# Phase B: the broadcast load of the softmax reciprocals moves from the scalar queue to the sync queue's load schedule

A Trainium2 kernel in raw Bass, reviewed for correctness before it was run.

## The reference

~~~python
import numpy as np
import jax
import jax.numpy as jnp
def _softmax(x, axis=-1):
    return jax.nn.softmax(x, axis=axis)
def _gelu(x):
    return jax.nn.gelu(x, approximate=True)
def _silu(x):
    return jax.nn.silu(x)
def _sigmoid(x):
    return jax.nn.sigmoid(x)
def _layernorm(x, axis=-1, eps=1e-05):
    m = jnp.mean(x, axis=axis, keepdims=True)
    v = jnp.var(x, axis=axis, keepdims=True)
    return (x - m) / jnp.sqrt(v + eps)
def _scatter_add(tgt, idx, src, axis=0):
    return tgt.at[idx].add(src)
def _segment_sum(src, seg, n):
    return jax.ops.segment_sum(src, seg, n)
kernel_name = 'mk_decoder_postln_d1_seqx_r8_cb9560'
def setup_inputs(seed: int=0):
    np.random.seed(seed)
    _w = jnp.asarray
    def _rec_inputs():
        import jax
        import jax.numpy as jnp
        _rk = jax.random.key(seed)
        x = -0.0003929 + 0.9999 * jax.random.normal(jax.random.fold_in(_rk, 1), (32, 56, 256), jnp.float32)
        _lenS = 56 - jax.random.randint(jax.random.fold_in(_rk, 7), (32,), 0, max(1, 56 // 4) + 1, jnp.int32)
        _lenS2 = 1500 - jax.random.randint(jax.random.fold_in(_rk, 8), (32,), 0, max(1, 1500 // 4) + 1, jnp.int32)
        _ctx_1024P = jax.random.normal(jax.random.fold_in(_rk, 11), (32, 16, 128), jnp.float32)
        _ctx_1024c = jax.random.dirichlet(jax.random.fold_in(_rk, 511), 0.3 * jnp.ones((16,), jnp.float32), (32, 1500))
        _ctx_1024t = jnp.einsum('bsk,bkd->bsd', _ctx_1024c, _ctx_1024P)
        _ctx_1024t = _ctx_1024t * jax.lax.rsqrt(jnp.mean(jnp.square(_ctx_1024t)) + 1e-12) * 0.953939
        ctx_1024 = -0.000494167 + 1.00018 * (_ctx_1024t + 0.3 * jax.random.normal(jax.random.fold_in(_rk, 611), (32, 1500, 128), jnp.float32))
        _validS = jnp.arange(56)[None, :] < _lenS[:, None]
        _validS2 = jnp.arange(1500)[None, :] < _lenS2[:, None]
        _causal = jnp.tril(jnp.ones((56, 56), dtype=bool))
        mask_BxS2_bf1 = jnp.ones((32, 1500), dtype=bool)
        return (x, ctx_1024, mask_BxS2_bf1)
    x, ctx_1024, mask_BxS2_bf1 = _rec_inputs()
    def _L0_attn_setup():
        import jax, jax.numpy as jnp
        import numpy as np
        IN_FEATURES = 256
        HEAD_NUM = 64
        D = IN_FEATURES // HEAD_NUM
        SCALE = float(np.sqrt(D))
        key = jax.random.key(seed)
        ks = jax.random.split(key, 9)
        F = IN_FEATURES
        x = jax.random.normal(ks[0], (4, 128, F), dtype=jnp.float32)
        w = lambda k: jax.random.normal(k, (F, F), dtype=jnp.float32) * 0.02
        b = lambda k: jax.random.normal(k, (F,), dtype=jnp.float32) * 0.01
        return {'x': x, 'Wq': w(ks[1]), 'bq': b(ks[2]), 'Wk': w(ks[3]), 'bk': b(ks[4]), 'Wv': w(ks[5]), 'bv': b(ks[6]), 'Wo': w(ks[7]), 'bo': b(ks[8])}
    _L0_attn_all = _L0_attn_setup()
    _L0_attn_in = {k: v for k, v in _L0_attn_all.items() if k in ('Wq', 'bq', 'Wk', 'bk', 'Wv', 'bv', 'Wo', 'bo')}
    del _L0_attn_all
    def _L0_xattn_setup():
        import jax, jax.numpy as jnp
        import numpy as np
        N_HEADS = 16
        N_KV_HEADS = 8
        HEAD_DIM = 128
        D_TEXT = 256
        D_VISION = 128
        GROUPS = N_HEADS // N_KV_HEADS
        key = jax.random.key(seed)
        ks = jax.random.split(key, 6)
        B, T_text, T_vis = (4, 256, 72)
        text_hidden = jax.random.normal(ks[0], (B, T_text, D_TEXT), dtype=jnp.float32)
        vision_tokens = jax.random.normal(ks[1], (B, T_vis, D_VISION), dtype=jnp.float32)
        vision_mask = jnp.ones((B, T_vis), dtype=bool)
        s = 0.02
        Wq = jax.random.normal(ks[2], (D_TEXT, N_HEADS * HEAD_DIM), dtype=jnp.float32) * s
        Wk = jax.random.normal(ks[3], (D_VISION, N_KV_HEADS * HEAD_DIM), dtype=jnp.float32) * s
        Wv = jax.random.normal(ks[4], (D_VISION, N_KV_HEADS * HEAD_DIM), dtype=jnp.float32) * s
        Wo = jax.random.normal(ks[5], (N_HEADS * HEAD_DIM, D_TEXT), dtype=jnp.float32) * s
        return {'text_hidden': text_hidden, 'vision_tokens': vision_tokens, 'vision_mask': vision_mask, 'Wq': Wq, 'Wk': Wk, 'Wv': Wv, 'Wo': Wo}
    _L0_xattn_all = _L0_xattn_setup()
    _L0_xattn_in = {k: v for k, v in _L0_xattn_all.items() if k in ('Wq', 'Wk', 'Wv', 'Wo')}
    del _L0_xattn_all
    def _L0_ffn_setup():
        import jax, jax.numpy as jnp
        import numpy as np
        E = 8
        TOP_K = 2
        H = 256
        I_MOE = 176
        I_SH = 704
        B, S = (2, 256)
        def _moe_forward(hidden_states, router_weight, gate_up_proj, down_proj, sh_gate_w, sh_up_w, sh_down_w, shared_gate_w):
            b, s, h = hidden_states.shape
            x = hidden_states.reshape(-1, h)
            shared = jnp.einsum('ti,hi->th', jax.nn.silu(x @ sh_gate_w.T) * (x @ sh_up_w.T), sh_down_w)
            logits = x @ router_weight.T
            probs = jax.nn.softmax(logits.astype(jnp.float32), axis=-1)
            top_v, top_i = jax.lax.top_k(probs, TOP_K)
            top_v = top_v / top_v.sum(axis=-1, keepdims=True)
            combine = (jax.nn.one_hot(top_i, E, dtype=top_v.dtype) * top_v[..., None]).sum(axis=1)
            out = jnp.zeros_like(x)
            for e in range(E):
                gu = x @ gate_up_proj[e].T
                gate, up = (gu[:, :I_MOE], gu[:, I_MOE:])
                cur = jax.nn.silu(gate) * up @ down_proj[e].T
                out = out + cur * combine[:, e:e + 1]
            out = out + jax.nn.sigmoid(x @ shared_gate_w.T) * shared
            return out.reshape(b, s, h)
        key = jax.random.key(seed)
        ks = jax.random.split(key, 8)
        scale = 0.02
        return {'hidden_states': jax.random.normal(ks[0], (B, S, H), dtype=jnp.float32), 'router_weight': jax.random.normal(ks[1], (E, H), dtype=jnp.float32) * scale, 'gate_up_proj': jax.random.normal(ks[2], (E, 2 * I_MOE, H), dtype=jnp.float32) * scale, 'down_proj': jax.random.normal(ks[3], (E, H, I_MOE), dtype=jnp.float32) * scale, 'sh_gate_w': jax.random.normal(ks[4], (I_SH, H), dtype=jnp.float32) * scale, 'sh_up_w': jax.random.normal(ks[5], (I_SH, H), dtype=jnp.float32) * scale, 'sh_down_w': jax.random.normal(ks[6], (H, I_SH), dtype=jnp.float32) * scale, 'shared_gate_w': jax.random.normal(ks[7], (1, H), dtype=jnp.float32) * scale}
    _L0_ffn_all = _L0_ffn_setup()
    _L0_ffn_in = {k: v for k, v in _L0_ffn_all.items() if k in ('router_weight', 'gate_up_proj', 'down_proj', 'sh_gate_w', 'sh_up_w', 'sh_down_w', 'shared_gate_w')}
    del _L0_ffn_all
    return {'x': x, 'ctx_1024': ctx_1024, 'mask_BxS2_bf1': mask_BxS2_bf1, 'L0_attn_Wq': _L0_attn_in['Wq'], 'L0_attn_bq': _L0_attn_in['bq'], 'L0_attn_Wk': _L0_attn_in['Wk'], 'L0_attn_bk': _L0_attn_in['bk'], 'L0_attn_Wv': _L0_attn_in['Wv'], 'L0_attn_bv': _L0_attn_in['bv'], 'L0_attn_Wo': _L0_attn_in['Wo'], 'L0_attn_bo': _L0_attn_in['bo'], 'L0_xattn_Wq': _L0_xattn_in['Wq'], 'L0_xattn_Wk': _L0_xattn_in['Wk'], 'L0_xattn_Wv': _L0_xattn_in['Wv'], 'L0_xattn_Wo': _L0_xattn_in['Wo'], 'L0_ffn_router_weight': _L0_ffn_in['router_weight'], 'L0_ffn_gate_up_proj': _L0_ffn_in['gate_up_proj'], 'L0_ffn_down_proj': _L0_ffn_in['down_proj'], 'L0_ffn_sh_gate_w': _L0_ffn_in['sh_gate_w'], 'L0_ffn_sh_up_w': _L0_ffn_in['sh_up_w'], 'L0_ffn_sh_down_w': _L0_ffn_in['sh_down_w'], 'L0_ffn_shared_gate_w': _L0_ffn_in['shared_gate_w']}
def reference(x, ctx_1024, mask_BxS2_bf1, L0_attn_Wq, L0_attn_bq, L0_attn_Wk, L0_attn_bk, L0_attn_Wv, L0_attn_bv, L0_attn_Wo, L0_attn_bo, L0_xattn_Wq, L0_xattn_Wk, L0_xattn_Wv, L0_xattn_Wo, L0_ffn_router_weight, L0_ffn_gate_up_proj, L0_ffn_down_proj, L0_ffn_sh_gate_w, L0_ffn_sh_up_w, L0_ffn_sh_down_w, L0_ffn_shared_gate_w):
    import jax
    import jax.numpy as jnp
    def _L0_attn_ref(x, Wq, bq, Wk, bk, Wv, bv, Wo, bo):
        import jax, jax.numpy as jnp
        import numpy as np
        IN_FEATURES = 256
        HEAD_NUM = 64
        D = IN_FEATURES // HEAD_NUM
        SCALE = float(np.sqrt(D))
        B, S, F = x.shape
        d = D
        h = F // d
        q = x @ Wq + bq
        k = x @ Wk + bk
        v = x @ Wv + bv
        def to_heads(t):
            return t.reshape(B, S, d, h).transpose(0, 2, 1, 3)
        q, k, v = (to_heads(q), to_heads(k), to_heads(v))
        scores = jnp.einsum('bdsh,bdth->bdst', q, k) / SCALE
        weights = jax.nn.softmax(scores, axis=-1)
        feats = jnp.einsum('bdst,bdth->bdsh', weights, v)
        feats = feats.transpose(0, 2, 1, 3).reshape(B, S, F)
        return feats @ Wo + bo
    def _L0_xattn_ref(text_hidden, vision_tokens, vision_mask, Wq, Wk, Wv, Wo):
        import jax, jax.numpy as jnp
        import numpy as np
        N_HEADS = 16
        N_KV_HEADS = 8
        HEAD_DIM = 128
        D_TEXT = 256
        D_VISION = 128
        GROUPS = N_HEADS // N_KV_HEADS
        B, T_text, _ = text_hidden.shape
        T_vis = vision_tokens.shape[1]
        scale = jnp.float32(np.sqrt(HEAD_DIM))
        q = (text_hidden @ Wq).reshape(B, T_text, N_HEADS, HEAD_DIM).transpose(0, 2, 1, 3)
        k = (vision_tokens @ Wk).reshape(B, T_vis, N_KV_HEADS, HEAD_DIM).transpose(0, 2, 1, 3)
        v = (vision_tokens @ Wv).reshape(B, T_vis, N_KV_HEADS, HEAD_DIM).transpose(0, 2, 1, 3)
        k = jnp.repeat(k, GROUPS, axis=1)
        v = jnp.repeat(v, GROUPS, axis=1)
        scores = jnp.einsum('bhtd,bhsd->bhts', q, k) / scale
        mask = vision_mask[:, None, None, :]
        scores = jnp.where(mask, scores, -jnp.inf)
        attn = jax.nn.softmax(scores, axis=-1)
        attn = jnp.nan_to_num(attn, nan=0.0)
        out = jnp.einsum('bhts,bhsd->bhtd', attn, v)
        out = out.transpose(0, 2, 1, 3).reshape(B, T_text, N_HEADS * HEAD_DIM)
        return out @ Wo
    def _L0_ffn_ref(hidden_states, router_weight, gate_up_proj, down_proj, sh_gate_w, sh_up_w, sh_down_w, shared_gate_w):
        import jax, jax.numpy as jnp
        import numpy as np
        E = 8
        TOP_K = 2
        H = 256
        I_MOE = 176
        I_SH = 704
        B, S = (2, 256)
        def _moe_forward(hidden_states, router_weight, gate_up_proj, down_proj, sh_gate_w, sh_up_w, sh_down_w, shared_gate_w):
            b, s, h = hidden_states.shape
            x = hidden_states.reshape(-1, h)
            shared = jnp.einsum('ti,hi->th', jax.nn.silu(x @ sh_gate_w.T) * (x @ sh_up_w.T), sh_down_w)
            logits = x @ router_weight.T
            probs = jax.nn.softmax(logits.astype(jnp.float32), axis=-1)
            top_v, top_i = jax.lax.top_k(probs, TOP_K)
            top_v = top_v / top_v.sum(axis=-1, keepdims=True)
            combine = (jax.nn.one_hot(top_i, E, dtype=top_v.dtype) * top_v[..., None]).sum(axis=1)
            out = jnp.zeros_like(x)
            for e in range(E):
                gu = x @ gate_up_proj[e].T
                gate, up = (gu[:, :I_MOE], gu[:, I_MOE:])
                cur = jax.nn.silu(gate) * up @ down_proj[e].T
                out = out + cur * combine[:, e:e + 1]
            out = out + jax.nn.sigmoid(x @ shared_gate_w.T) * shared
            return out.reshape(b, s, h)
        return _moe_forward(hidden_states, router_weight, gate_up_proj, down_proj, sh_gate_w, sh_up_w, sh_down_w, shared_gate_w)
    x = _layernorm(x + _L0_attn_ref(x, L0_attn_Wq, L0_attn_bq, L0_attn_Wk, L0_attn_bk, L0_attn_Wv, L0_attn_bv, L0_attn_Wo, L0_attn_bo), axis=-1)
    x = _layernorm(x + _L0_xattn_ref(x, ctx_1024, mask_BxS2_bf1, L0_xattn_Wq, L0_xattn_Wk, L0_xattn_Wv, L0_xattn_Wo), axis=-1)
    x = _layernorm(x + _L0_ffn_ref(x, L0_ffn_router_weight, L0_ffn_gate_up_proj, L0_ffn_down_proj, L0_ffn_sh_gate_w, L0_ffn_sh_up_w, L0_ffn_sh_down_w, L0_ffn_shared_gate_w), axis=-1)
    return x
_drawn_inputs = setup_inputs
def setup_inputs(seed=0):
    import zlib
    import numpy as np
    out = dict(_drawn_inputs(seed))
    spreads = {}
    factors = {'L0_attn_Wq': 8.0,
     'L0_attn_bq': 8.0,
     'L0_attn_Wk': 8.0,
     'L0_attn_bk': 8.0,
     'L0_attn_Wv': 3.806,
     'L0_attn_bv': 8.0,
     'L0_attn_Wo': 3.662,
     'L0_attn_bo': 5.883,
     'L0_xattn_Wq': 8.0,
     'L0_xattn_Wk': 8.0,
     'L0_ffn_router_weight': 6.49,
     'L0_ffn_gate_up_proj': 5.668,
     'L0_ffn_down_proj': 5.681,
     'L0_ffn_sh_gate_w': 4.05,
     'L0_ffn_sh_up_w': 3.994,
     'L0_ffn_sh_down_w': 4.012,
     'L0_ffn_shared_gate_w': 8.0}
    for name, (base, spread) in spreads.items():
        noise = np.random.default_rng([zlib.crc32(name.encode()), seed]).standard_normal(out[name].shape)
        drawn = base * np.exp(spread * noise) if base else spread * noise
        out[name] = jnp.asarray(drawn.astype(out[name].dtype))
    for name, factor in factors.items():
        out[name] = (out[name] * factor).astype(out[name].dtype)
    return out
~~~

## The kernel before

This version passed the check below.

Parts that the change does not touch are left out, as marked.

~~~python
from contextlib import ExitStack
import numpy as np
import concourse.bass as bass
from concourse import mybir
ALU = mybir.AluOpType
ACT = mybir.ActivationFunctionType
AX = mybir.AxisListType
F32 = mybir.dt.float32
F32R = mybir.dt.float32r
BF16 = mybir.dt.bfloat16
U8 = mybir.dt.uint8
B, S, F = 32, 56, 256
KC = F // 128
PAIR = 2 * S
NPAIR = B // 2
TILES = 4
BLK = TILES * PAIR
NBLK = NPAIR // TILES
SA_HEADS, SA_D = 4, 64
SA_SCALE = 1.0 / np.sqrt(F // 64)
CTX, CD = 1500, 128
XH, XKV = 16, 8
X_SCALE = 1.0 / np.sqrt(128.0)
CH = 12
CK = CTX // CH
FILLS = 3
FW = CTX // FILLS
ROWS = XH * S
UNITS = (4, 3)
SLOTS = 4
WIDE = UNITS[0] * 128
EXPERTS, I_MOE, I_SH = 8, 176, 704
NR = EXPERTS + 1
IW = EXPERTS * I_MOE + I_SH
IC = -(-IW // 128)
EPS = 1e-5
BIG = 1e30
TOP_MIN = -1e25
RDEN_MAX = 2.0
# ... lines 40 to 56 left out
def phase_a(nc, D, M_hi, M_lo, q_in, cT_in):
    with ExitStack() as ctx:
        def sb(name, shape, dt=F32):
            return ctx.enter_context(nc.sbuf_tensor(name, shape, dt))
        def sem(name):
            return ctx.enter_context(nc.semaphore("a_" + name))
        bank = [ctx.enter_context(nc.psum_tensor(f"a_bank{j}", [128, 512], F32)) for j in range(8)]
# ... lines 64 to 95 left out
        den = sb("a_den", [PAIR, TILES, SA_HEADS])
        rden = sb("a_rden", [PAIR, TILES, SA_HEADS])
        z = sb("a_z", [PAIR, TILES, F])
        y = sb("a_y", [PAIR, TILES, F])
# ... lines 100 to 104 left out
        A_HEADS = [slice(k, k + 4) for k in range(0, XH, 4)]
# ... lines 106 to 124 left out
        LOADS = 8
        FOLDS = XH
        QBANK = 6
        QH = XH // 2
        PARTS = len(q_stored)
        PH = XH // PARTS
# ... lines 131 to 147 left out
        def _(sp):
# ... lines 149 to 153 left out
            sp.dma_start(bqk[:, 1], D["bk"]).then_inc(loaded, 16)
            sp.dma_start(bv[:], D["bv"].partition_broadcast(PAIR)).then_inc(loaded, 16)
            sp.dma_start(bo[:], D["bo"].partition_broadcast(PAIR)).then_inc(loaded, 16)
            sp.dma_start(own_q[:], D["own_q"]).then_inc(loaded, 16)
            sp.dma_start(other_k[:], D["other_k"]).then_inc(loaded, 16)
# ... lines 159 to 165 left out
            def load(i):
                sp.wait_ge(xT_split, 2 * i)
                sp.wait_ge(xb_done, i)
                sp.dma_start(xT[:], D["xT"][:, :, bass.ts(i, BLK)]).then_inc(x_loaded, 16)
                sp.dma_start(x[:], D["x"][:, bass.ts(i, TILES), :]).then_inc(x_loaded, 16)
            def store_y(i):
                for t in range(TILES):
                    sp.wait_ge(y_done, TILES * i + t + 1)
                    sp.dma_start(D["y1"][:, bass.ds(i * TILES + t, 1), :], y[:, t:t + 1]).then_inc(y_stored, 16)
            def store_q(j, parts):
                for part in parts:
                    for k in range(2):
                        sp.wait_ge(q_taken[k], QH * j + PH // 2 * (part + 1))
                    sp.dma_start(D["q"][:, bass.ds(2 * TILES * j, 2 * TILES), part * PH * S:(part + 1) * PH * S],
                                 q_stage[:, :, part * PH:(part + 1) * PH, :].rearrange("p b h q -> p b (h q)")).then_inc(
                                     q_stored[part], 16)
# ... lines 182 to 194 left out
            store_q(NBLK - 1, range(PARTS))
            sp.wait_ge(y_stored, 16 * NPAIR)
            for part in range(PARTS):
                sp.wait_ge(q_stored[part], 16 * NBLK)
# ... lines 199 to 357 left out
        def _(dve):
# ... lines 359 to 371 left out
            def block_dve(i, past):
# ... lines 373 to 391 left out
                for t in range(TILES):
                    dve.wait_ge(e_done, SA_HEADS * (TILES * i + t + 1))
                    dve.reciprocal(rden[:, t, :], den[:, t, :]).then_inc(rden_done, 1)
                    dve.wait_ge(rden_done, TILES * i + t + 1)
                    dve.tensor_tensor(e[:, t], e[:, t], rden[:, t, :].unsqueeze(2).to_broadcast(
                        [PAIR, SA_HEADS, PAIR]), ALU.mult).then_inc(e_normed, 1)
                    if t < 3:
# ... lines 399 to 411 left out
                        dve.wait_ge(p_done, 2 * i + t // 2 + 1)
                    dve.tensor_tensor(z[:, t, :], bank[4 + t // 2][0:PAIR, (t % 2) * F:(t % 2 + 1) * F], xb[:, t, :], ALU.add).then_inc(z_done, 1)
                    dve.wait_ge(z_done, n + 1)
                    norm_stats(dve, z[:, t, :], stats[:, t, :], mv[:, t, :], stat_chain, 2 * n, (loaded, 16)).then_inc(var_done, 1)
                take((11,), (10, 11))
                for t in range(TILES):
                    n = TILES * i + t
                    dve.wait_ge(rstd_done, n + 1)
                    if past and t == 0:
                        dve.wait_ge(y_stored, 16 * TILES * i)
                    dve.tensor_scalar(y[:, t, :], z[:, t, :], mv[:, t, 0:1], mv[:, t, 1:2],
                                      ALU.subtract, ALU.mult).then_inc(y_done, 1)
                take((13, 15), (12, 13, 14, 15))
                for k in range(2):
                    dve.wait_ge(yT_hi_done, 2 * i + k + 1)
                    dve.tensor_tensor(two_tiles(yT_lo, k), turned(k), two_tiles(yT_hi, k).bitcast(F32),
                                      ALU.subtract).then_inc(yT_lo_done, 1)
            every_block(dve, block_dve)
            for h in range(1, XH, 2):
                take_head(dve, dve.tensor_copy, NBLK - 1, h, 2)
        @block.gpsimd
        def _(pool):
            pool.wait_ge(half_set, 1)
            def split_xT(i, first=False):
                waits = [(x_loaded, 32 * (i + 1))]
                if not first:
                    waits.append((v_done, 2 * i))
                wait_apart(pool, (half_set, 1), *waits)
                pool.tensor_scalar(xT_hi[:], xT[:], 1.0, 0.0, ALU.mult, ALU.add).then_inc(xT_split, 1)
                pool.wait_ge(xT_split, 2 * i + 1)
                pool.tensor_tensor(xT_lo[:], xT[:], xT_hi[:].bitcast(F32), ALU.subtract).then_inc(xT_split, 1)
            def block_pool(i, first=False, last=False):
                if not first:
                    pool.wait_ge(z_done, TILES * i)
                pool.tensor_tensor(xb[:], x[:], bo[:].unsqueeze(1).to_broadcast([PAIR, TILES, F]),
                                   ALU.add).then_inc(xb_done, 1)
                if not last:
                    split_xT(i + 1)
                for t in range(TILES):
                    pool.wait_ge(var_done, TILES * i + t + 1)
                    pool.tensor_tensor(mv[:, t, 1:2], mv[:, t, 1:2], half[:], ALU.pow).then_inc(rstd_done, 1)
            split_xT(0, first=True)
            pool.wait_ge(loaded, 16 * LOADS)
            block_pool(0, first=True)
            with pool.Fori(1, NBLK - 1) as i:
                block_pool(i)
            block_pool(NBLK - 1, last=True)
def phase_b(nc, D, M_hi, M_lo, q_in, cT_in):
    with ExitStack() as ctx:
        def sb(name, shape, dt=F32):
            return ctx.enter_context(nc.sbuf_tensor("b_" + name, shape, dt))
        def sem(name):
            return ctx.enter_context(nc.semaphore("b_" + name))
        def ps(name):
            return ctx.enter_context(nc.psum_tensor("b_" + name, [128, 512], F32))
        score_bank = [ps(f"score{j}") for j in range(FILLS)]
        turn_bank = [ps(f"turn{j}") for j in range(3)]
        out_bank = [ps(f"out{j}") for j in range(2)]
        ident = sb("ident", [128, 128])
        half = sb("half", [PAIR, 1])
        q_hi = sb("q_hi", [128, 2, ROWS], F32R)
        q_lo = sb("q_lo", [128, 2, ROWS], F32R)
        cT_hi = sb("cT_hi", [128, 2, CTX], F32R)
        cT_lo = sb("cT_lo", [128, 2, CTX], F32R)
        c_in = sb("c_in", [CK, CH * CD])
        c_hi = sb("c_hi", [CK, 2, CH * CD], F32R)
        c_lo = sb("c_lo", [CK, 2, CH * CD], F32R)
        mask_in = sb("mask_in", [128, CTX], U8)
        mask_add = sb("mask_add", [128, 2, CTX], BF16)
        p = [sb(f"p{k}", [128, UNITS[k], CTX]) for k in range(2)]
        top = sb("top", [128, 2, UNITS[0], FILLS + 1])
        top_min = sb("top_min", [128, FILLS + 1])
        shift = sb("shift", [128, 2, UNITS[0]])
        den = sb("den", [128, 2, UNITS[0]])
        rden = sb("rden", [128, 2, UNITS[0]])
        rden_all = sb("rden_all", [128, 2, WIDE])
        pT_hi = sb("pT_hi", [CK, 3, WIDE], F32R)
        pT_lo = sb("pT_lo", [CK, 3, WIDE], F32R)
        oT = sb("oT", [128, XH, 2, S])
        oT_hi = sb("oT_hi", [128, XH, 2, S], F32R)
        oT_lo = sb("oT_lo", [128, XH, 2, S], F32R)
        y1_res = sb("y1_res", [PAIR, F])
        z = sb("z", [PAIR, F])
        y2 = sb("y2", [PAIR, F])
        stats = sb("stats", [PAIR, 6])
        mv = sb("mv", [PAIR, 2])
        const_loaded, const_set = sem("const_loaded"), sem("const_set")
        q_loaded, cT_loaded, c_loaded, mask_loaded = sem("q_loaded"), sem("cT_loaded"), sem("c_loaded"), sem("mask_loaded")
        res_loaded, y2_stored = sem("res_loaded"), sem("y2_stored")
        q_split, cT_split, c_split, mask_ready = sem("q_split"), sem("cT_split"), sem("c_split"), sem("mask_ready")
        fill_done, fill_taken = sem("fill_done"), sem("fill_taken")
        shift_done, exp_done = sem("shift_done"), sem("exp_done")
        turned, hi_done, lo_done, pv_done = sem("turned"), sem("hi_done"), sem("lo_done"), sem("pv_done")
        rden_done, rden_stored = sem("rden_done"), sem("rden_stored")
        rden_loaded = [sem("rden_loaded_even"), sem("rden_loaded_odd")]
        oT_done, oT_hi_done, oT_lo_done, proj_done = sem("oT_done"), sem("oT_hi_done"), sem("oT_lo_done"), sem("proj_done")
        z_done, stat_chain, var_done, rstd_done, y2_done = sem("z_done"), sem("stat_chain"), sem("var_done"), sem("rstd_done"), sem("y2_done")
        CONSTS = 1
        STEPS = SLOTS * CH
        TURN_LAG = CH + 3
        PV_LAG = TURN_LAG + 2
        RDEN_AT, STORE_AT, LOAD_AT = 3, 4, 11
        SCALE_AT, ROUND_AT = 4, 5
        PROJECT_AT, NORM_AT, NORM_OUT_AT = CH + 10, CH + 11, 2 * CH + 8
        OT_OPS = 2
        TAIL = PV_LAG + 3
        def units(slot):
            return UNITS[slot % 2]
        unit0 = [sum(units(k) for k in range(slot)) for slot in range(SLOTS + 1)]
        PUNITS = unit0[SLOTS]
        PFILLS = FILLS * PUNITS
        def fills_at(n):
            slot, k = n // CH, n % CH
            count = FILLS * units(slot)
            return [(slot, m) for m in range(count) if m * CH // count == k]
        def slot_before(i, slot, k):
            return i + (slot - k) // SLOTS, (slot - k) % SLOTS
        def lagging(i, n, lag, first, last):
            if (first and n < lag) or (last and n - lag >= STEPS):
                return None
            return i + (n - lag) // STEPS, (n - lag) % STEPS
        def lagging_slot(i, n, k, first, last):
            slot = n // CH
            if (first and slot < k) or (last and slot - k >= SLOTS):
                return None
            return slot_before(i, slot, k)
        block = ctx.enter_context(nc.Block())
        @block.sync
        def _(sp):
            def load_q(i, b):
                sp.wait_ge(q_split, 2 * (2 * i + b))
                sp.dma_start(q_in[:], D["q"][:, bass.ds(2 * i + b, 1)].rearrange("p a n -> p (a n)")).then_inc(q_loaded, 16)
            def load_scores(i, b, first=False):
                n = 2 * i + b
                if not (first and b == 0):
                    sp.wait_ge(cT_split, 2 * n)
                    sp.dma_start(cT_in[:], D["ctxT"][bass.ds(n, 1)].rearrange("a d s -> (a d) s")).then_inc(cT_loaded, 16)
                if not (first and b == 0):
                    wait_apart(sp, (const_loaded, 16), (mask_ready, n))
                sp.dma_start(mask_in[:], D["mask"][bass.ds(n, 1)].rearrange("a s -> (a s)").partition_broadcast(
                    128)).then_inc(mask_loaded, 16)
            def load_values(i, b, first=False):
                n = 2 * i + b
                if not (first and b == 0):
                    sp.wait_ge(c_split, 2 * n)
                sp.dma_start(c_in[:], D["ctx"][bass.ds(n, 1)].rearrange("a p n -> (a p) n")).then_inc(c_loaded, 16)
            def residual(i):
                sp.dma_start(y1_res[:], D["y1"][:, bass.ds(i, 1), :].rearrange("p a f -> p (a f)")).then_inc(res_loaded, 16)
            def store(i):
                sp.wait_ge(y2_done, i + 1)
                sp.dma_start(D["y2"][:, bass.ds(i, 1), :].rearrange("p a f -> p (a f)"), y2[:]).then_inc(y2_stored, 16)
            load_scores(0, 0, first=True)
            load_values(0, 0, first=True)
            sp.dma_start(ident[:], D["ident"]).then_inc(const_loaded, 16)
            load_q(0, 1)
            load_scores(0, 1, first=True)
            load_values(0, 1, first=True)
            def loads(i, first=False):
                load_q(i, 0)
                load_scores(i, 0)
                load_values(i, 0)
                load_q(i, 1)
                load_scores(i, 1)
                if not first:
                    store(i - 2)
                residual(i - 1)
                load_values(i, 1)
            loads(1, first=True)
            with sp.Fori(2, NPAIR) as i:
                loads(i)
            store(NPAIR - 2)
            residual(NPAIR - 1)
            store(NPAIR - 1)
            sp.wait_ge(y2_stored, 16 * NPAIR)
        @block.tensor
        def _(pe):
            def fill(i, slot, m, first):
                u, j, b = m // FILLS, m % FILLS, slot // 2
                n = FILLS * unit0[slot] + m
                if m == 0 and slot % 2 == 0:
                    pe.wait_ge(q_split, 2 * (2 * i + b + 1))
                    pe.wait_ge(cT_split, 2 * (2 * i + b + 1))
                if not (first and n < FILLS):
                    pe.wait_ge(fill_taken, PFILLS * i + n - FILLS + 1)
                out = score_bank[j][:, 0:FW]
                keys = slice(j * FW, (j + 1) * FW)
                rows = slice(WIDE * (slot % 2) + 128 * u, WIDE * (slot % 2) + 128 * (u + 1))
                pe.matmul(out, q_hi[:, b, rows], cT_hi[:, b, keys], start=True, stop=False)
                pe.matmul(out, q_hi[:, b, rows], cT_lo[:, b, keys], start=False, stop=False)
                pe.matmul(out, q_lo[:, b, rows], cT_hi[:, b, keys], start=False, stop=True).then_inc(fill_done, 1)
            def turn(i, n, first):
                slot, c = n // CH, n % CH
                if first and n == 0:
                    pe.wait_ge(const_loaded, 16 * CONSTS)
                if c == 0:
                    pe.wait_ge(exp_done, PUNITS * i + unit0[slot + 1])
                if not (first and n < 3):
                    pe.wait_ge(lo_done, STEPS * i + n - 2)
                for u in range(units(slot)):
                    mm = pe.transpose(turn_bank[n % 3][0:CK, u * 128:(u + 1) * 128],
                                      p[slot % 2][:, u, c * CK:(c + 1) * CK], ident[:])
                mm.then_inc(turned, 1)
            def weigh(i, n, first):
                slot, c = n // CH, n % CH
                b, w = slot // 2, 128 * units(slot)
                if c == 0:
                    if not (first and slot < 2):
                        pe.wait_ge(oT_done, OT_OPS * (SLOTS * i + slot - 1))
                    if slot == 1 and not first:
                        pe.wait_ge(z_done, i)
                    pe.wait_ge(c_split, 2 * (2 * i + b + 1))
                pe.wait_ge(lo_done, STEPS * i + n + 1)
                out = out_bank[slot % 2][:, 0:w]
                hi, lo = c_hi[:, b, c * CD:(c + 1) * CD], c_lo[:, b, c * CD:(c + 1) * CD]
                pe.matmul(out, hi, pT_hi[:, n % 3, 0:w], start=(c == 0), stop=False)
                pe.matmul(out, hi, pT_lo[:, n % 3, 0:w], start=False, stop=False)
                pe.matmul(out, lo, pT_hi[:, n % 3, 0:w], start=False, stop=(c == CH - 1)).then_inc(pv_done, 1)
            def project(i):
                pe.wait_ge(oT_lo_done, 2 * (i + 1))
                for h in range(XH):
                    terms = ((oT_hi, M_hi), (oT_hi, M_lo), (oT_lo, M_hi))
                    for n, (o, M) in enumerate(terms):
                        mm = pe.matmul(out_bank[1][0:PAIR, 0:F], o[:, h].rearrange("p b q -> p (b q)"), M[:, h, :],
                                       start=(h == 0 and n == 0), stop=(h == XH - 1 and n == len(terms) - 1))
                mm.then_inc(proj_done, 1)
            def lag_step(i, n, first, last=False):
                if at := lagging(i, n, TURN_LAG, first, last):
                    turn(*at, first)
                if at := lagging(i, n, PV_LAG, first, last):
                    weigh(*at, first)
                if n == PROJECT_AT and not first:
                    project(i - 1)
            def pair_pe(i, first=False):
                for n in range(STEPS):
                    for slot, m in fills_at(n):
                        fill(i, slot, m, first)
                    lag_step(i, n, first)
            pair_pe(0, first=True)
            with pe.Fori(1, NPAIR) as i:
                pair_pe(i)
            for n in range(STEPS, STEPS + TAIL):
                lag_step(NPAIR - 1, n, False, last=True)
            project(NPAIR - 1)
        @block.scalar
        def _(act):
            def p_round(i, n, first):
                g, w = STEPS * i + n, 128 * units(n // CH)
                act.wait_ge(turned, g + 1)
                if not (first and n < 3):
                    act.wait_ge(pv_done, g - 2)
                act.copy(pT_hi[:, n % 3, 0:w], turn_bank[n % 3][0:CK, 0:w]).then_inc(hi_done, 1)
            def exps(i, slot, u):
                act.wait_ge(shift_done, PUNITS * i + unit0[slot] + u + 1)
                row = p[slot % 2][:, u, :]
                act.activation(row, row, ACT.Exp, bias=shift[:, slot % 2, u:u + 1], scale=float(X_SCALE),
                               accum_out=den[:, slot % 2, u:u + 1]).then_inc(exp_done, 1)
            def store_rden(i, slot):
                u = units(slot)
                act.wait_ge(rden_done, SLOTS * i + slot + 1)
                act.dma_start(D["rden"][bass.ds(i, 1), slot, 0:128 * u].rearrange("a (u q) -> q (a u)", q=128),
                              rden[:, slot % 2, 0:u], allow_slow_non_contiguous=True).then_inc(rden_stored, 16)
            def load_rden(i, slot):
                w = 128 * units(slot)
                act.wait_ge(rden_stored, 16 * (SLOTS * i + slot + 1))
                act.dma_start(rden_all[:, slot % 2, 0:w],
                              D["rden"][bass.ds(i, 1), slot, 0:w].rearrange("a n -> (a n)").partition_broadcast(
                                  128)).then_inc(rden_loaded[slot % 2], 16)
            def oT_round(i, slot):
                b = slot // 2
                act.wait_ge(oT_done, OT_OPS * (SLOTS * i + slot + 1))
                act.copy(oT_hi[:, :, b, :], oT[:, :, b, :]).then_inc(oT_hi_done, 1)
            def exp_step(i, n, first, last=False):
                if at := lagging(i, n, 1, first, last):
                    for slot, m in fills_at(at[1]):
                        if m % FILLS == FILLS - 1:
                            exps(at[0], slot, m // FILLS)
            def lag_step(i, n, first, last=False):
                if at := lagging(i, n, TURN_LAG, first, last):
                    p_round(*at, first)
                if n % CH == STORE_AT and (at := lagging_slot(i, n, 1, first, last)):
                    store_rden(*at)
                if n % CH == LOAD_AT and (at := lagging_slot(i, n, 1, first, last)):
                    load_rden(*at)
                if n % CH == ROUND_AT and (at := lagging_slot(i, n, 2, first, last)) and at[1] % 2:
                    oT_round(*at)
            def pair_act(i, first=False):
                for n in range(STEPS):
                    lag_step(i, n, first)
                    exp_step(i, n, first)
            act.copy(q_hi[:, 0, :], q_in[:]).then_inc(q_split, 1)
            act.copy(cT_hi[:, 0, :], cT_in[:]).then_inc(cT_split, 1)
            pair_act(0, first=True)
            with act.Fori(1, NPAIR) as i:
                pair_act(i)
            for n in range(STEPS, STEPS + TAIL):
                lag_step(NPAIR - 1, n, False, last=True)
                exp_step(NPAIR - 1, n, False, last=True)
        @block.vector
        def _(dve):
            dve.memset(half[:], -0.5).then_inc(const_set, 1)
            dve.memset(top[:], TOP_MIN).then_inc(const_set, 1)
            dve.wait_ge(const_set, 2)
            def scores(i, slot, m, first):
                u, j, b = m // FILLS, m % FILLS, slot // 2
                waits = [(fill_done, PFILLS * i + FILLS * unit0[slot] + m + 1)]
                if m == 0 and slot % 2 == 0:
                    waits.append((mask_ready, 2 * i + b + 1))
                if u == 0 and not (first and slot < 2):
                    waits.append((turned, CH * (SLOTS * i + slot - 2) + (j + 1) * (CH // FILLS)))
                wait_apart(dve, (const_loaded, 16 * CONSTS), *waits)
                keys = slice(j * FW, (j + 1) * FW)
                dve.tensor_tensor_reduce(out=p[slot % 2][:, u, keys], in0=score_bank[j][:, 0:FW],
                                         in1=mask_add[:, b, keys], scale=1.0, scalar=-3.0e38,
                                         op0=ALU.add, op1=ALU.max,
                                         accum_out=top[:, slot % 2, u, j:j + 1]).then_inc(fill_taken, 1)
            def shifts(i, slot, u):
                dve.wait_ge(fill_taken, PFILLS * i + FILLS * (unit0[slot] + u + 1))
                dve.tensor_scalar(top_min[:], top[:, slot % 2, u, :], -float(X_SCALE), None, ALU.mult, ALU.min,
                                  accum_out=shift[:, slot % 2, u:u + 1]).then_inc(shift_done, 1)
            def p_rest(i, n):
                w = 128 * units(n // CH)
                dve.wait_ge(hi_done, STEPS * i + n + 1)
                dve.tensor_tensor(pT_lo[:, n % 3, 0:w], turn_bank[n % 3][0:CK, 0:w],
                                  pT_hi[:, n % 3, 0:w].bitcast(F32), ALU.subtract).then_inc(lo_done, 1)
            def reciprocals(i, slot):
                par, u = slot % 2, units(slot)
                dve.wait_ge(exp_done, PUNITS * i + unit0[slot + 1])
                dve.reciprocal(rden[:, par, 0:u], den[:, par, 0:u]).then_inc(rden_done, 1)
            def scale_out(i, slot, first):
                b, par = slot // 2, slot % 2
                shared, cut = WIDE // S, WIDE % S
                dve.wait_ge(pv_done, CH * (SLOTS * i + slot + 1))
                dve.wait_ge(rden_loaded[par], 16 * (2 * i + b + 1))
                if slot == 0 and not first:
                    dve.wait_ge(proj_done, i)
                if slot % 2 == 0:
                    whole, r0 = range(0, shared), 0
                    part, q0 = slice(shared * S, WIDE), 0
                else:
                    whole, r0 = range(shared + 1, XH), S - cut
                    part, q0 = slice(0, S - cut), cut
                cols = slice(r0, r0 + S * len(whole))
                dve.scalar_tensor_tensor(oT[:, whole[0]:whole[-1] + 1, b, :],
                                         rden_all[:, par, cols].rearrange("p (h q) -> p h q", q=S), RDEN_MAX,
                                         out_bank[par][:, cols].rearrange("p (h q) -> p h q", q=S),
                                         ALU.min, ALU.mult).then_inc(oT_done, 1)
                dve.scalar_tensor_tensor(oT[:, shared, b, q0:q0 + part.stop - part.start], rden_all[:, par, part], RDEN_MAX,
                                         out_bank[par][:, part], ALU.min, ALU.mult).then_inc(oT_done, 1)
            def norm(i):
                dve.wait_ge(proj_done, i + 1)
                dve.wait_ge(res_loaded, 16 * (i + 1))
                dve.tensor_tensor(z[:], out_bank[1][0:PAIR, 0:F], y1_res[:], ALU.add).then_inc(z_done, 1)
                dve.wait_ge(z_done, i + 1)
                norm_stats(dve, z[:], stats[:], mv[:], stat_chain, 2 * i, (const_loaded, 16)).then_inc(var_done, 1)
            def norm_out(i, first=False):
                dve.wait_ge(rstd_done, i + 1)
                if not first:
                    dve.wait_ge(y2_stored, 16 * i)
                dve.tensor_scalar(y2[:], z[:], mv[:, 0:1], mv[:, 1:2], ALU.subtract, ALU.mult).then_inc(y2_done, 1)
            def fill_step(i, n, first):
                for slot, m in fills_at(n):
                    scores(i, slot, m, first)
                    if m % FILLS == FILLS - 1:
                        shifts(i, slot, m // FILLS)
            def lag_step(i, n, first, last=False):
                if at := lagging(i, n, TURN_LAG, first, last):
                    p_rest(*at)
                if n % CH == SCALE_AT and (at := lagging_slot(i, n, 2, first, last)):
                    scale_out(*at, first)
                if n % CH == RDEN_AT and (at := lagging_slot(i, n, 1, first, last)):
                    reciprocals(*at)
                if n == NORM_AT and not first:
                    norm(i - 1)
                if n == NORM_OUT_AT and not first:
                    norm_out(i - 1)
            def pair_dve(i, first=False):
                for n in range(STEPS):
                    fill_step(i, n, first)
                    lag_step(i, n, first)
            dve.wait_ge(q_split, 1)
            dve.tensor_tensor(q_lo[:, 0, :], q_in[:], q_hi[:, 0, :].bitcast(F32), ALU.subtract).then_inc(q_split, 1)
            dve.wait_ge(cT_split, 1)
            dve.tensor_tensor(cT_lo[:, 0, :], cT_in[:], cT_hi[:, 0, :].bitcast(F32), ALU.subtract).then_inc(cT_split, 1)
            pair_dve(0, first=True)
            with dve.Fori(1, NPAIR) as i:
                pair_dve(i)
            for n in range(STEPS, STEPS + TAIL):
                lag_step(NPAIR - 1, n, False, last=True)
            norm(NPAIR - 1)
            norm_out(NPAIR - 1)
        @block.gpsimd
        def _(pool):
# ... lines 804 to 833 left out
            def values_in(i, b, first):
                n = 2 * i + b
                split(c_hi, c_lo, c_in[:], c_loaded, n + 1, c_split, pv_done, 2 * CH * (n - 1), i, b, first)
            def oT_rest(i, b):
                pool.wait_ge(oT_hi_done, 2 * i + b + 1)
                pool.tensor_tensor(oT_lo[:, :, b, :], oT[:, :, b, :], oT_hi[:, :, b, :].bitcast(F32),
                                   ALU.subtract).then_inc(oT_lo_done, 1)
            for b in range(2):
                scores_in(0, b, True)
                values_in(0, b, True)
            with pool.Fori(1, NPAIR) as i:
                for b in range(2):
                    scores_in(i, b, False)
# ... lines 847 to 849 left out
            for b in range(2):
                oT_rest(NPAIR - 1, b)
            rstd(NPAIR - 1)
def phase_c(nc, D):
    with ExitStack() as ctx:
        def sb(name, shape, dt=F32):
            return ctx.enter_context(nc.sbuf_tensor("c_" + name, shape, dt))
        def sem(name):
            return ctx.enter_context(nc.semaphore("c_" + name))
        def ps(name):
            return ctx.enter_context(nc.psum_tensor("c_" + name, [128, 512], F32))
# ... lines 861 to 864 left out
        W_IN, W_SLOTS = 2 * KC, 4
# ... lines 866 to 893 left out
        H_DEEP = 3
# ... lines 895 to 913 left out
        LOADS = 4
        LOGITS = 4
        CHAIN = LOGITS + 21
        NORM_AT = 2
        TURN_AT, ROUTE_AT, LOGITS_AT, EXP_AT, PICK_AT, WEIGHTS_AT = (5, 6), 8, 9, 10, (11, 12), 13
# ... lines 919 to 931 left out
        W_PARTS = [sum(len(w_parts(k)) for k in range(c + 1)) for c in range(IC)]
# ... lines 933 to 939 left out
        def _(sp):
# ... lines 941 to 945 left out
            def store(i):
                for t in range(TILES):
                    sp.wait_ge(y_done, TILES * i + t + 1)
                    sp.dma_start(D["out"][:, bass.ds(i * TILES + t, 1), :], y[:, t:t + 1]).then_inc(y_stored, 16)
            def load_next(i, first, last):
                if not last:
                    sp.wait_ge(y2_turned, KC * (i + 1))
                    sp.dma_start(y2[:], D["y2"][:, bass.ts(i + 1, TILES), :]).then_inc(y2_loaded, 16)
                if not first:
                    sp.wait_ge(z_done, TILES * i)
                sp.dma_start(y2_res[:], D["y2"][:, bass.ts(i, TILES), :]).then_inc(res_loaded, 16)
            for c in range(IC):
                m = rows_of(c)
# ... lines 959 to 972 left out
            store(NBLK - 1)
            sp.wait_ge(y_stored, 16 * NPAIR)
        @block.tensor
        def _(pe):
# ... lines 977 to 1261 left out
def decoder_layer(nc, D):
    with ExitStack() as ctx:
        M_hi = ctx.enter_context(nc.sbuf_tensor("M_hi", [128, XH, F], F32R))
        M_lo = ctx.enter_context(nc.sbuf_tensor("M_lo", [128, XH, F], F32R))
        q_in = ctx.enter_context(nc.sbuf_tensor("q_in", [128, ROWS], F32))
        cT_in = ctx.enter_context(nc.sbuf_tensor("cT_in", [128, CTX], F32))
# ... lines 1268 to 1270 left out
def layouts(x, ctx_1024, mask_BxS2_bf1, L0_attn_Wq, L0_attn_bq, L0_attn_Wk, L0_attn_bk, L0_attn_Wv, L0_attn_bv,
# ... lines 1272 to 1274 left out
    def rows(w):
        return w.reshape(KC, 128, -1).transpose(1, 0, 2)
    tokens = x.reshape(NPAIR, PAIR, F)
    moe = L0_ffn_gate_up_proj.reshape(EXPERTS, 2, I_MOE, F)
    gate = np.concatenate([moe[:, 0].reshape(-1, F), L0_ffn_sh_gate_w])
    up = np.concatenate([moe[:, 1].reshape(-1, F), L0_ffn_sh_up_w])
    return {
        "x": tokens.transpose(1, 0, 2),
        "xT": rows(x.reshape(B * S, F).T),
        "ctx": ctx_1024.reshape(B, CK, CH * CD),
        "ctxT": ctx_1024.reshape(B, CK, CH, CD).transpose(0, 3, 2, 1).reshape(B, CD, CTX),
        "mask": mask_BxS2_bf1.view(np.uint8).reshape(B, CK, CH).transpose(0, 2, 1).reshape(B, CTX),
        "wq": rows(L0_attn_Wq), "wk": rows(L0_attn_Wk), "wv": rows(L0_attn_Wv), "wo": rows(L0_attn_Wo),
        "bq": L0_attn_bq.reshape(KC, 128).T, "bk": L0_attn_bk.reshape(KC, 128).T,
# ... lines 1289 to 1309 left out
def kernel(**inputs):
# ... lines 1311 to 1314 left out
    for name, a in {**layouts(**{k: np.asarray(v) for k, v in inputs.items()}), **constants()}.items():
        a = np.ascontiguousarray(a)
        arrays["in_" + name] = a
        D[name] = nc.dram_tensor("in_" + name, a.shape, mybir.dt.from_np(a.dtype), kind="ExternalInput").ap()
    D["y1"] = nc.dram_tensor("y1_store", (PAIR, NPAIR, F), F32, kind="Internal").ap()
    D["q"] = nc.dram_tensor("q_store", (128, B, ROWS), F32, kind="Internal").ap()
    D["rden"] = nc.dram_tensor("rden_store", (NPAIR, SLOTS, WIDE), F32, kind="Internal").ap()
    D["y2"] = nc.dram_tensor("y2_store", (PAIR, NPAIR, F), F32, kind="Internal").ap()
    D["out"] = nc.dram_tensor("out", (PAIR, NPAIR, F), F32, kind="ExternalOutput").ap()
# ... lines 1324 to 1327 left out
~~~

## The change

The cross-attention phase stores each slot's reciprocal denominators to DRAM and reads them back broadcast over 128 partitions. The change takes the read-back off the scalar engine, whose instruction stream is busy with exponentials and rounding, and gives it to the sync engine. There the loads are threaded between the prefetches of queries, context and values, so that each one is issued after its store and before the vector engine scales that slot's output. The scalar engine keeps only the small stores and no longer stops for their completion.

~~~diff
--- before.py
+++ after.py
@@ -509,9 +509,9 @@
         CONSTS = 1
         STEPS = SLOTS * CH
         TURN_LAG = CH + 3
         PV_LAG = TURN_LAG + 2
-        RDEN_AT, STORE_AT, LOAD_AT = 3, 4, 11
+        RDEN_AT, STORE_AT = 3, 4
         SCALE_AT, ROUND_AT = 4, 5
         PROJECT_AT, NORM_AT, NORM_OUT_AT = CH + 10, CH + 11, 2 * CH + 8
         OT_OPS = 2
         TAIL = PV_LAG + 3
@@ -565,23 +565,38 @@
             sp.dma_start(ident[:], D["ident"]).then_inc(const_loaded, 16)
             load_q(0, 1)
             load_scores(0, 1, first=True)
             load_values(0, 1, first=True)
+            def load_rden(i, slot):
+                w = 128 * units(slot)
+                sp.wait_ge(rden_stored, 16 * (SLOTS * i + slot + 1))
+                sp.dma_start(rden_all[:, slot % 2, 0:w],
+                              D["rden"][bass.ds(i, 1), slot, 0:w].rearrange("a n -> (a n)").partition_broadcast(
+                                  128)).then_inc(rden_loaded[slot % 2], 16)
             def loads(i, first=False):
                 load_q(i, 0)
                 load_scores(i, 0)
+                if not first:
+                    load_rden(i - 2, 3)
                 load_values(i, 0)
+                load_rden(i - 1, 0)
                 load_q(i, 1)
                 load_scores(i, 1)
                 if not first:
                     store(i - 2)
                 residual(i - 1)
+                load_rden(i - 1, 1)
                 load_values(i, 1)
+                load_rden(i - 1, 2)
             loads(1, first=True)
             with sp.Fori(2, NPAIR) as i:
                 loads(i)
+            load_rden(NPAIR - 2, 3)
+            load_rden(NPAIR - 1, 0)
             store(NPAIR - 2)
             residual(NPAIR - 1)
+            for slot in range(1, SLOTS):
+                load_rden(NPAIR - 1, slot)
             store(NPAIR - 1)
             sp.wait_ge(y2_stored, 16 * NPAIR)
         @block.tensor
         def _(pe):
@@ -669,14 +684,8 @@
                 u = units(slot)
                 act.wait_ge(rden_done, SLOTS * i + slot + 1)
                 act.dma_start(D["rden"][bass.ds(i, 1), slot, 0:128 * u].rearrange("a (u q) -> q (a u)", q=128),
                               rden[:, slot % 2, 0:u], allow_slow_non_contiguous=True).then_inc(rden_stored, 16)
-            def load_rden(i, slot):
-                w = 128 * units(slot)
-                act.wait_ge(rden_stored, 16 * (SLOTS * i + slot + 1))
-                act.dma_start(rden_all[:, slot % 2, 0:w],
-                              D["rden"][bass.ds(i, 1), slot, 0:w].rearrange("a n -> (a n)").partition_broadcast(
-                                  128)).then_inc(rden_loaded[slot % 2], 16)
             def oT_round(i, slot):
                 b = slot // 2
                 act.wait_ge(oT_done, OT_OPS * (SLOTS * i + slot + 1))
                 act.copy(oT_hi[:, :, b, :], oT[:, :, b, :]).then_inc(oT_hi_done, 1)
@@ -689,10 +698,8 @@
                 if at := lagging(i, n, TURN_LAG, first, last):
                     p_round(*at, first)
                 if n % CH == STORE_AT and (at := lagging_slot(i, n, 1, first, last)):
                     store_rden(*at)
-                if n % CH == LOAD_AT and (at := lagging_slot(i, n, 1, first, last)):
-                    load_rden(*at)
                 if n % CH == ROUND_AT and (at := lagging_slot(i, n, 2, first, last)) and at[1] % 2:
                     oT_round(*at)
             def pair_act(i, first=False):
                 for n in range(STEPS):
~~~

## The check

The check is the build for the chip, then a run in the instruction-level simulator with its race detector on. The run must end, and the outputs must be finite and agree with the reference within bounds. The ways it can end:

A. it passes
B. a data race: two accesses to the same memory (SBUF, PSUM or DRAM) that nothing orders, a PSUM bank conflict among them
C. a semaphore race: a wait that different increments can meet, or an increment or clear that is not ordered with a wait and can change what the wait sees
D. deadlock or hang: instructions wait on each other for ever, whether the build finds the cycle, the simulator stops, or the run times out
E. NaN or inf turns up in an output or on the way
F. wrong values: finite, but they differ from the reference by more than the check allows
G. a read of memory that was never written or still holds another tile's data, or an access out of bounds
H. the build refuses the kernel: no space, an operand or instruction that the hardware rules do not allow, or a check of the builder such as low-precision accumulation
I. the chip stops the program with an error

## The review, before the run

Write k = SLOTS*i + slot. Step 12s+c means slot s, chunk c of a pair.

**Load counts and order.** `loads(1)` issues (0,0), (0,1), (0,2). Each later trip issues (i-2,3), (i-1,0), (i-1,1), (i-1,2). The tail issues (14,3), (15,0) and (15,1..3). That is 64 loads in slot order, 32 on each `rden_loaded` semaphore, matching `16 * (2 * i + b + 1)`. Safe.

**Deadlock.** The sync queue now blocks on compute progress, so each wait was placed in time.
- (i-2,3) needs the store at step 4 of pair i-1 and is used at step 16. It precedes `load_values(i, 0)`, whose `c_split` wait may need that scaling.
- (i-1,0) needs step 16 and is used at 28. It precedes `store(i - 2)`, which needs `norm_out` at step 32.
- (i-1,1) needs step 28 and is used at 40. `store(i - 2)` before it needs only step 32.
- (i-1,2) needs step 40 and is used at step 4 of the next pair. `load_values(i, 1)` before it needs `pv_done` from about step 40, and perhaps `oT_round` at 41, which only slots 0 and 1 feed.
- The tail reaches step 67. Store (15,3) is at 52 and its scaling at 64.

No cycle found. Part of the Pool loop is hidden, but either order of its `oT_rest` and `values_in` works.

**`rden_all` reuse.** Load k overwrites what `scale_out` of k-2 read. `rden_stored` for k follows `rden_done` for k, and that reciprocal is at step 12(slot+1)+3. `scale_out` of k-2 is at 12·slot+4, earlier in the same vector stream. Ordered, given in-order completion on that engine.

**`rden` reuse.** `reciprocals` of k+2 overwrites the source of store k. The scalar engine's own wait used to cover this. Now the vector engine has already waited on `rden_loaded` for k in `scale_out` of k, at step 4 of slot+2. The overwrite is at step 3 of slot+3. That load was issued after `rden_stored` for k. Ordered.

**`rden_loaded`.** Two semaphores by parity. Load k+2 cannot be issued before `scale_out` of k has waited, by the chain above. Safe.

**`rden_stored`: least trusted.** All stores share this one semaphore, and the sync engine waits for intermediate values: `sp.wait_ge(rden_stored, 16 * (SLOTS * i + slot + 1))`.

Before the change, the scalar engine made that wait itself at `LOAD_AT` = 11 of slot+1. Its next store came at `STORE_AT` = 4 of slot+2. At most one store was therefore in flight.

Now the scalar engine never waits on `rden_stored`. Store k+1 waits only for `act.wait_ge(rden_done, ...)`, the reciprocal at `RDEN_AT` = 3 of slot+2. The first vector instruction that knows store k landed is `scale_out` of k, at `SCALE_AT` = 4 of slot+2, one step later.

The other waits do not help. `p_round` at that step depends, through `turned` and `lo_done`, on the vector engine's step 1. `oT_done` refers to older slots. The prefetches issued after the sync wait feed the next pair's fills or weights.

So nothing orders store (0,1) after store (0,0) completes, and the wait for 16 can be met by parts of both. The Trainium skill's DMA page warns of exactly this: each store's 16 is made of separate per-engine completions, so two transfers in flight on one semaphore can satisfy a wait early. Sharing the scalar queue does not order completion. Elsewhere the kernel separates such semaphores (`rden_loaded` by parity, `q_stored[part]`) or waits for whole batches (`16 * LOADS`).

In simulated time a slot is much longer than a small store, so values would probably be right and no real overlap would occur. A detector that goes by ordering should still report it; one that goes by timing would not.

**Shapes and numerics.** The DRAM slice, broadcast and width `w` are unchanged. `bass.ds(i - 2, 1)` follows the existing `store(i - 2)`. The arithmetic is untouched. No uninitialised read found.

Chances: A 20%, B 7%, C 65%, D 4%, E 0.5%, F 1%, G 1%, H 1%, I 0.5%.

Forecast: C

## The result

The version failed with a semaphore race.

~~~text
SemaphoreRace: Activation (I-3651) increments semaphore 169:b_rden_stored from 16 to 32 and is not ordered after SP (I-1916)'s wait for it >= 16, which can be met by Activation (I-3608) (incremented it to 16) and also by this update: on hardware the wait may pass after either.
~~~

## The repair

A later version passed the same check. Against the failing version:

~~~diff
--- before.py
+++ after.py
@@ -496,19 +496,20 @@
         stats = sb("stats", [PAIR, 6])
         mv = sb("mv", [PAIR, 2])
         const_loaded, const_set = sem("const_loaded"), sem("const_set")
         q_loaded, cT_loaded, c_loaded, mask_loaded = sem("q_loaded"), sem("cT_loaded"), sem("c_loaded"), sem("mask_loaded")
         res_loaded, y2_stored = sem("res_loaded"), sem("y2_stored")
         q_split, cT_split, c_split, mask_ready = sem("q_split"), sem("cT_split"), sem("c_split"), sem("mask_ready")
         fill_done, fill_taken = sem("fill_done"), sem("fill_taken")
         shift_done, exp_done = sem("shift_done"), sem("exp_done")
         turned, hi_done, lo_done, pv_done = sem("turned"), sem("hi_done"), sem("lo_done"), sem("pv_done")
-        rden_done, rden_stored = sem("rden_done"), sem("rden_stored")
+        rden_done = sem("rden_done")
+        rden_stored = [sem(f"rden_stored{k}") for k in range(SLOTS)]
         rden_loaded = [sem("rden_loaded_even"), sem("rden_loaded_odd")]
         oT_done, oT_hi_done, oT_lo_done, proj_done = sem("oT_done"), sem("oT_hi_done"), sem("oT_lo_done"), sem("proj_done")
         z_done, stat_chain, var_done, rstd_done, y2_done = sem("z_done"), sem("stat_chain"), sem("var_done"), sem("rstd_done"), sem("y2_done")
         CONSTS = 1
         STEPS = SLOTS * CH
         TURN_LAG = CH + 3
         PV_LAG = TURN_LAG + 2
         RDEN_AT, STORE_AT = 3, 4
         SCALE_AT, ROUND_AT = 4, 5
@@ -562,19 +563,19 @@
                 sp.dma_start(D["y2"][:, bass.ds(i, 1), :].rearrange("p a f -> p (a f)"), y2[:]).then_inc(y2_stored, 16)
             load_scores(0, 0, first=True)
             load_values(0, 0, first=True)
             sp.dma_start(ident[:], D["ident"]).then_inc(const_loaded, 16)
             load_q(0, 1)
             load_scores(0, 1, first=True)
             load_values(0, 1, first=True)
             def load_rden(i, slot):
                 w = 128 * units(slot)
-                sp.wait_ge(rden_stored, 16 * (SLOTS * i + slot + 1))
+                sp.wait_ge(rden_stored[slot], 16 * (i + 1))
                 sp.dma_start(rden_all[:, slot % 2, 0:w],
                               D["rden"][bass.ds(i, 1), slot, 0:w].rearrange("a n -> (a n)").partition_broadcast(
                                   128)).then_inc(rden_loaded[slot % 2], 16)
             def loads(i, first=False):
                 load_q(i, 0)
                 load_scores(i, 0)
                 if not first:
                     load_rden(i - 2, 3)
                 load_values(i, 0)
@@ -678,19 +679,19 @@
             def exps(i, slot, u):
                 act.wait_ge(shift_done, PUNITS * i + unit0[slot] + u + 1)
                 row = p[slot % 2][:, u, :]
                 act.activation(row, row, ACT.Exp, bias=shift[:, slot % 2, u:u + 1], scale=float(X_SCALE),
                                accum_out=den[:, slot % 2, u:u + 1]).then_inc(exp_done, 1)
             def store_rden(i, slot):
                 u = units(slot)
                 act.wait_ge(rden_done, SLOTS * i + slot + 1)
                 act.dma_start(D["rden"][bass.ds(i, 1), slot, 0:128 * u].rearrange("a (u q) -> q (a u)", q=128),
-                              rden[:, slot % 2, 0:u], allow_slow_non_contiguous=True).then_inc(rden_stored, 16)
+                              rden[:, slot % 2, 0:u], allow_slow_non_contiguous=True).then_inc(rden_stored[slot], 16)
             def oT_round(i, slot):
                 b = slot // 2
                 act.wait_ge(oT_done, OT_OPS * (SLOTS * i + slot + 1))
                 act.copy(oT_hi[:, :, b, :], oT[:, :, b, :]).then_inc(oT_hi_done, 1)
             def exp_step(i, n, first, last=False):
                 if at := lagging(i, n, 1, first, last):
                     for slot, m in fills_at(at[1]):
                         if m % FILLS == FILLS - 1:
                             exps(at[0], slot, m // FILLS)
~~~

## Why

**The lines.** Every store of the reciprocals adds to one semaphore: `rden[:, slot % 2, 0:u], allow_slow_non_contiguous=True).then_inc(rden_stored, 16)`. The moved load waits for intermediate values of it on another engine: `sp.wait_ge(rden_stored, 16 * (SLOTS * i + slot + 1))`.

Such a wait means "my store has landed" only if the next store cannot begin to increment before my store has landed or the wait has passed.

**Before the change.** The scalar engine stored at `STORE_AT` = 4 and made the same wait itself, in `load_rden` at `LOAD_AT` = 11 of the same slot. Its next store stood a slot further on in its own program. So each store was issued only after the wait for the previous one.

**After the change.** The scalar engine has no wait on `rden_stored` at all. `store_rden` keeps only `act.wait_ge(rden_done, SLOTS * i + slot + 1)`.

Take pair 0, where step 12s + c is chunk c of slot s.
- At step 16 the scalar engine issues store (0,0), which takes the semaphore from 0 to 16.
- In `loads(1)` the sync engine waits for `16 * (0 + 0 + 1)` = 16 before load (0,0).
- At step 27 the vector engine takes reciprocals for slot 1 (`RDEN_AT` = 3).
- At step 28 that `rden_done` releases store (0,1), which takes the semaphore from 16 to 32.
- Also at step 28 the vector engine runs `scale_out` for slot 0 (`SCALE_AT` = 4). This is its first wait on load (0,0), through `rden_loaded`.

The reciprocals that release store (0,1) come one step before the vector engine learns that the sync engine's wait has passed. No other path leads from that wait to the second store. The second store's increment is therefore unordered with the wait for 16.

The message says this with the same numbers: the update "from 16 to 32" is not ordered after the wait for ">= 16", which the earlier update also meets. The same gap stands between later neighbouring stores; the tool printed only this pair.

**The repair.** It makes four semaphores, `rden_stored = [sem(f"rden_stored{k}") for k in range(SLOTS)]`. The store increments `rden_stored[slot]` and the load waits `sp.wait_ge(rden_stored[slot], 16 * (i + 1))`. Each semaphore now gets one store per pair, so after pair i's store it stands at exactly 16 * (i + 1).

The next store on the same semaphore belongs to the same slot of pair i+1.
- The vector engine waits for load (i, slot) at step 4 of the second slot after it.
- It computes the next reciprocals for that semaphore at step 3 of the fifth slot after it.
- The chain from wait to load, `rden_loaded`, `scale_out`, `rden_done` and the next store orders the increment after the wait.

This cures the race: no other store can now meet the wait. The split of `rden_done` onto its own line changes nothing.

**Not settled.** By the same count, two semaphores by parity would give such a chain too: the reciprocals two slots on come at step 3 of the third slot, after that `scale_out`. That was not run. No run shows whether the stores ever overlapped or gave wrong values.

## On a chip

Possibly, but nothing shown measures it. The Trainium skill's DMA page says that a transfer's 16 is counted engine by engine and that two transfers in flight on one semaphore can satisfy a wait early, seen on trn2 as stale reads; here a load could then fetch reciprocals that had not all landed. By the code the stores are twelve steps apart, so it would need a store still unfinished when the next one starts.

## The review in hindsight

The forecast of C was right, down to the pair of stores the tool named. The deciding step was comparing `RDEN_AT` = 3 with `SCALE_AT` = 4 of the same slot: "one step later" shows that the vector engine releases the next store before it can know of the sync engine's wait. Asking what the scalar engine's removed wait used to guarantee led there.

One flaw is real. Under "`rden` reuse" the review says "That load was issued after `rden_stored` for k. Ordered." That assumes that the wait proves store k complete, which the later paragraph on `rden_stored` shows it does not. The verdict on that buffer should have been conditional on the semaphore.

## What to carry to other kernels

When a wait moves from the engine that issues the transfers to another engine, look for what the old wait also did: it may have kept a second transfer off the same semaphore. For each wait on an intermediate value of a semaphore that transfers increment, find the next increment of that semaphore and trace a chain to it, from the wait or from the landing of the transfers that the wait counts; a distance of many steps in the schedule is not an order. If there is no chain, give the transfers that can be in flight together separate semaphores, as the passing version does by slot, and trace the chain again on each of them.
